# A change to a kernel

A Trainium2 kernel in raw Bass. Each change is traced through the code before it is run; then its result is given, and at the end why.

## The inputs

From the reference program:

~~~python
kernel_name = 'mk_flamingo_gated_d2_seqx_r4_1506d0'
~~~

The reference program's inputs, by name, type and shape:

~~~text
x: float32 [8, 256, 1024]
ctx_4096: float32 [8, 256, 1024]
g_xattn: float32 [2]
g_ffn: float32 [2]
L0_ffn_gate_w: float32 [16, 1024]
L0_ffn_u: float32 [1792, 1024]
L0_ffn_g: float32 [1792, 1024]
L0_ffn_d: float32 [1024, 1792]
L1_xattn_Wq: float32 [1024, 1024]
L1_xattn_bq: float32 [1024]
L1_xattn_Wk: float32 [1024, 1024]
L1_xattn_bk: float32 [1024]
L1_ffn_w_gate: float32 [512, 1024]
L1_ffn_s_wgate: float32 [512]
L1_ffn_w_up: float32 [512, 1024]
L1_ffn_s_wup: float32 [512]
L1_ffn_w_down: float32 [1024, 512]
L1_ffn_s_wdown: float32 [1024]
L1_ffn_inv_gate: float32 [1024]
L1_ffn_inv_up: float32 [1024]
L1_ffn_inv_inter: float32 [512]
~~~

## The kernel

This version passes the check below. Parts that the changes do not touch are left out, as marked.

~~~python
from contextlib import ExitStack, contextmanager
import numpy as np
import concourse.bass as bass
from concourse import mybir
from concourse.alu_op_type import AluOpType as ALU
F32 = mybir.dt.float32
F32R = mybir.dt.float32r
BF16 = mybir.dt.bfloat16
I32 = mybir.dt.int32
U32 = mybir.dt.uint32
ACT = mybir.ActivationFunctionType
AX_X = mybir.AxisListType.X
P = 128
B, L, D = 8, 256, 1024
TILES = B * L // P
KD = D // P
# ... lines 17 to 22 left out
    held = []
    def take(name):
        held.append(nc.alloc_semaphore(name=name))
# ... lines 26 to 36 left out
def at_least(eng, sem, n):
    if not isinstance(n, int) or n > 0:
        eng.wait_ge(sem, n)
# ... lines 40 to 61 left out
def lag_attention(nc, x, ctx, gate, tables, Wk, Wk_home, X, scales_after, produced):
    C = 512
    with ExitStack() as ctx_:
        def sb(name, shape, dt=F32):
            return ctx_.enter_context(nc.sbuf_tensor("la_" + name, shape, dt))
        held = ctx_.enter_context(phase_semaphores(nc, reuse=True))
        def sem(name):
            return held("la_" + name)
        bank = [ctx_.enter_context(nc.psum_tensor(f"la_bank{i}", [P, 512], F32)) for i in range(8)]
# ... lines 71 to 81 left out
        spare = sb("spare", [P, 1])
# ... lines 83 to 91 left out
        zeros = sb("zeros", [P, D])
        ident = sb("ident", [P, P])
# ... lines 94 to 103 left out
        names = """tab_in gate_in Wk_in zeroed filled consts added dchain
# ... lines 105 to 107 left out
        s = {n: sem(n) for n in names}
        norm = BatchScale(nc, ctx_, "first_ln")
        norm.signal_with(sem)
        scales_after.signal_with(sem)
        x_in = sem("x_in")
        v_in = [sem(f"v_in{h}") for h in range(2)]
# ... lines 114 to 116 left out
        def steps(eng, step):
            def one(u, b, h):
                def on(off):
                    if isinstance(u, int) and not 0 <= u + off < U:
                        return None
                    return u + off, b + (h + off) // 2, (h + off) % 2
                step(on, b + 2 if h == 1 and not (isinstance(b, int) and b + 2 >= B) else None)
            for u in range(-2, 2):
                one(u, u // 2, u % 2)
            with eng.Fori(1, B - 2) as b:
                one(2 * b, b, 0)
                one(2 * b + 1, b, 1)
            for u in range(U - 4, U + 1):
                one(u, u // 2, u % 2)
        @block.sync
        def _(sp):
            def load_x(b):
                at_least(sp, x_in, 16 * b)
                sp.dma_start(X[:, bass.ds(2 * b, 2), :], x[bass.ds(b, 1)].rearrange("o (j p) d -> p (o j) d", p=P)).then_inc(x_in, 16)
            def load_v(u, b, h):
                at_least(sp, s["spec_v2"], u - 1)
                src = ctx[bass.ds(b, 1), :, h * C:(h + 1) * C].rearrange("o (j p) c -> p (o j) c", p=P)
# ... lines 139 to 146 left out
            def fill(tile):
                sp.dma_start(produced[bass.ds(tile * P, P), :], zeros[:]).then_inc(s["filled"], 16)
            sp.wait_ge(s["zeroed"], 1)
            FEWEST = 2 * B * L // P
            with sp.Fori(1, B - 2) as b:
# ... lines 152 to 159 left out
            for tile in range(FEWEST + 2 * (B - 3), MAX_TILES):
                fill(tile)
            sp.wait_ge(s["filled"], 16 * (MAX_TILES - FEWEST))
            sp.wait_ge(s["Wk_in"], 16)
        @block.gpsimd
        def _(pool):
            pool.memset(ident[:], 1.0).then_inc(s["pchain"], 1)
            pool.wait_ge(s["pchain"], 1)
            pool.affine_select(out=ident[:], in_=ident[:], compare_op=ALU.is_equal, fill=0.0, base=0,
                               pattern=[[-1, P]], channel_multiplier=1).then_inc(s["consts"], 1)
            pool.memset(no_first[:], 1.0).then_inc(s["pchain"], 1)
            pool.wait_ge(s["pchain"], 2)
            pool.memset(no_first[0:1, :], 0.0).then_inc(s["consts"], 1)
# ... lines 173 to 176 left out
            def c_sums(u):
                at_least(pool, s["prods"], 4 * u + 2)
                at_least(pool, s["corr_pe"], 2 * u)
                pool.tensor_tensor(cs[:, 0, :], prod[:, 0, :], prod[:, 1, :], ALU.add).then_inc(s["sums"], 1)
                at_least(pool, s["prods"], 4 * u + 4)
                pool.tensor_tensor(cs[:, 1, :], prod[:, 2, :], prod[:, 3, :], ALU.subtract).then_inc(s["sums"], 1)
            def o_sum(u, i):
# ... lines 184 to 186 left out
                pool.tensor_tensor(osum[:, i, :], oprod[:, a, :], oprod[:, a + 1, :],
                                   ALU.add if i % 2 == 0 else ALU.subtract).then_inc(s["osums"], 1)
# ... lines 189 to 201 left out
        def _(act):
            act.wait_ge(s["gate_in"], 16)
            act.activation(tg[:], graw[:], ACT.Tanh).then_inc(s["tgd"], 1)
            act.wait_ge(s["consts"], 2)
            def normalise(u, b, h, j):
                at_least(act, s["spec_q"], u)
                tile = 2 * b + j
                xs = X[:, bass.ds(tile, 1), halfsl(h)]
                act.wait_ge(norm.ready, b + 1)
                scale, bias = norm.scale[:, bass.ds(tile, 1)], norm.shift[:, bass.ds(tile, 1)]
                act.activation(q_n[:, j, :], xs, ACT.Identity, scale=scale, bias=bias).then_inc(s["q_ready"], 1)
# ... lines 213 to 260 left out
        def _(dve):
# ... lines 262 to 274 left out
            def top_lags(u, between):
                def finish(c, part):
                    if c < 0:
                        return dve.memset(spare[:], 0.0)
# ... lines 279 to 286 left out
                for c in range(4):
# ... lines 288 to 292 left out
                    reached("top_chain")
                    dve.tensor_scalar(neg_max[:, c:c + 1], top[:, c, 0:1], -1.0, None, ALU.mult).then_inc(s["maxed"], 1)
                    count("top_chain", dve.match_replace(rest[:], top[:, c, 0:8], corr[:, c, :], LOWEST))
                    reached("top_chain")
                    count("top_chain", finish(c - 1, 1))
                    count("top_chain", dve.max(top[:, c, 8:16], rest[:]))
                    reached("top_chain")
                    count("top_chain", dve.tensor_copy(nextv[:, 0:TOPK - 8], top[:, c, 8:TOPK]))
                    reached("top_chain")
                    count("wdone", finish(c - 1, 2))
                    count("wdone2", dve.match_replace(rest[:], nextv[:], rest[:], LOWEST))
                    reached("wdone2")
                count("top_chain", finish(3, 0))
                reached("top_chain")
                count("top_chain", finish(3, 1))
                reached("top_chain")
# ... lines 309 to 314 left out
            def reached(name):
# ... lines 316 to 325 left out
            def add(u, b, h):
                at_least(dve, s["out_pe"], u + 1)
                for j in range(2):
                    xs = X[:, bass.ds(2 * b + j, 1), halfsl(h)]
                    i = dve.scalar_tensor_tensor(out=xs, in0=bank[4 + j][:].rearrange("p (a c) -> p a c", a=1), scalar=tg[:, 0:1], in1=xs, op0=ALU.mult, op1=ALU.add)
# ... lines 331 to 336 left out
            def step(on, due):
# ... lines 338 to 347 left out
                if before:
                    add(*before)
# ... lines 350 to 353 left out
                if due is not None:
                    dve.wait_ge(x_in, 16 * (due + 1))
                    norm.variance(dve, X, due)
                    norm.tables(dve, due)
            dve.wait_ge(x_in, 16)
# ... lines 359 to 362 left out
        def _(pe):
            pe.wait_ge(s["tab_in"], 16)
            pe.wait_ge(s["consts"], 1)
# ... lines 366 to 388 left out
                    o = bank[2 + c // 2][:, (c % 2) * L:(c % 2 + 1) * L]
                    for i in range(2):
                        m = full_product(pe, o, cs[:, i, cols], lag_t(i), i == 0, i == 1)
                    if c % 2:
                        m.then_inc(s["corr_pe"], 1)
            def turn_weights(u):
                at_least(pe, s["wdone"], 5 * u + 5)
                at_least(pe, s["oprods"], 8 * u)
                for j in range(2):
                    for c in range(4):
                        m = pe.transpose(bank[6 + j][:, c * P:(c + 1) * P], wt[:, c, j * P:(j + 1) * P], ident[:])
                m.then_inc(s["wtr"], 1)
            def weight_spectra(u):
                at_least(pe, s["wt_ready"], 2 * u + 2)
                at_least(pe, s["added"], u)
                for i in range(4):
                    for j in range(2):
                        m = full_product(pe, bank[4 + i][:], seq_t(j, i), wT[:, j, :], j == 0, j == 1)
                m.then_inc(s["wspec"], 1)
            def positions(u):
                at_least(pe, s["osums"], 4 * u + 4)
                for j in range(2):
                    for i in range(4):
                        m = full_product(pe, bank[4 + j][:], pos_t(i, j), osum[:, i, :], i == 0, i == 3)
                m.then_inc(s["out_pe"], 1)
            def step(on, due):
                before, now, after = on(-1), on(0), on(1)
                if after:
                    spectra(*after)
                if before:
                    positions(before[0])
                if now:
                    turn_weights(now[0])
                if after:
                    correlate(after[0])
                if now:
                    weight_spectra(now[0])
            steps(pe, step)
# ... lines 427 to 433 stand in the diff
        def sb(name, shape):
            return ctx.enter_context(nc.sbuf_tensor(f"{tag}_{name}", shape, F32))
        self.tag = tag
        self.stats = sb("stats", [P, 2, 2, 6])
        self.mv = sb("mv", [P, 2, 2])
        small = sb("small", [P, 5, 2])
        self.var, self.root, self.power, self.step, self.now = (small[:, i, :] for i in range(5))
        self.scale, self.shift = (sb(n, [P, TILES]) for n in ("scale", "shift"))
    def signal_with(self, sem):
        self.chain, self.var_ready, self.power_set, self.root_ready, self.ready = (
            sem(f"{self.tag}_{n}") for n in ("chain", "var_ready", "power_set", "root_ready", "ready"))
    def prepare(self, pool):
        pool.memset(self.power, -0.5).then_inc(self.power_set, 1)
    def on_pool(self, pool, b):
        if isinstance(b, int) and b == 0:
            pool.wait_ge(self.power_set, 1)
        pool.wait_ge(self.var_ready, b + 1)
        pool.tensor_tensor(self.root, self.var, self.power, ALU.pow).then_inc(self.root_ready, 1)
    def variance(self, dve, X, b):
        dve.memset(self.step, 0.0)
        for j in range(2):
            for g in range(2):
                x = X[:, bass.ds(2 * b + j, 1), g * 512:(g + 1) * 512].rearrange("p o d -> p (o d)")
                last = dve.bn_stats(self.stats[:, j, g, :], x)
        last.then_inc(self.chain, 1)
        dve.wait_ge(self.chain, self.LINKS * b + 1)
        dve.memset(self.step, 0.0)
        for j in range(2):
            last = dve.bn_aggr(self.mv[:, j, :], self.stats[:, j, :, :].rearrange("p a b -> p (a b)"))
        last.then_inc(self.chain, 1)
        dve.wait_ge(self.chain, self.LINKS * b + 2)
        dve.tensor_scalar(self.var, self.mv[:, :, 1], EPS, None, ALU.add).then_inc(self.var_ready, 1)
    def tables(self, dve, b):
        dve.wait_ge(self.root_ready, b + 1)
        dve.tensor_tensor(self.step, self.root, self.root, ALU.mult).then_inc(self.chain, 1)
        dve.wait_ge(self.chain, self.LINKS * b + 3)
        dve.tensor_tensor(self.step, self.step, self.var, ALU.mult).then_inc(self.chain, 1)
        dve.wait_ge(self.chain, self.LINKS * b + 4)
        dve.tensor_scalar(self.step, self.step, -0.5, 1.5, ALU.mult, ALU.add).then_inc(self.chain, 1)
# ... lines 473 to 475 left out
        dve.tensor_scalar(self.scale[:, bass.ds(2 * b, 2)], self.now, 1.0, None, ALU.mult)
        dve.scalar_tensor_tensor(out=self.shift[:, bass.ds(2 * b, 2)], in0=self.mv[:, :, 0], scalar=-1.0, in1=self.now,
                                 op0=ALU.mult, op1=ALU.mult).then_inc(self.ready, 1)
EARLY = 4
# ... lines 480 to 482 left out
def merged_product(pe, out, W, n):
    for k in range(KD):
        last = pe.matmul(out, W[1][:, k, (n // 2) * P:(n // 2 + 1) * P], W[0][:, k, (n % 2) * 512:(n % 2 + 1) * 512],
                         start=(k == 0), stop=(k == KD - 1))
    return last
def route(nc, gate_wT, X, norm, normal, token_of, token, place, slots, weights, first_tile, Wq, W, M32, bq, bk,
          shift, key_bias, constant):
    with ExitStack() as ctx:
        def sb(name, shape, dt=F32):
            return ctx.enter_context(nc.sbuf_tensor("rt_" + name, shape, dt))
        held = ctx.enter_context(phase_semaphores(nc))
        def sem(name):
            return held("rt_" + name)
        RING = 4
        bank = [ctx.enter_context(nc.psum_tensor(f"rt_bank{i}", [P, 512], F32)) for i in range(8)]
        xn = sb("xn", [P, RING, D])
        xnT = [sb(f"xnT{i}", [P, KD, P]) for i in range(2)]
        gw = sb("gw", [P, KD, EXPERTS])
        ident = sb("ident", [P, P])
        before = sb("before", [P, P])
# ... lines 503 to 518 left out
        no_token = sb("no_token", [P, ROW_TILES], I32)
# ... lines 520 to 522 left out
        by_bias = sb("by_bias", [P, 2, D])
        key_sum = sb("key_sum", [P, KD])
        names = "gw_in consts turned xnT_act xnT_dve logits one xn_ready chain sums_pe slots_ready ex_ready gap_ready no_token no_list placed b_in wq_in dot by_bias columns key_sum key_hi m_pe m_out".split()
        s = {n: sem(n) for n in names}
        stored = [sem(f"stored{i}") for i in range(RING)]
        block = ctx.enter_context(nc.Block())
        @block.sync
        def _(sp):
# ... lines 531 to 535 left out
            for t in range(TILES):
                if t == TILES // 2:
                    sp.dma_start(W[1][:], Wq.rearrange("(k p) n -> p k n", p=P)).then_inc(s["wq_in"], 16)
                sp.wait_ge(s["xn_ready"], t + 1)
                sp.dma_start(normal[t * P:(t + 1) * P, :], xn[:, t % RING, :]).then_inc(stored[t % RING], 16)
# ... lines 541 to 543 left out
        def _(pool):
            pool.memset(ones[:], 1.0).then_inc(s["one"], 1)
            pool.wait_ge(s["one"], 1)
            pool.affine_select(out=ident[:], in_=ones[:], compare_op=ALU.is_equal, fill=0.0, base=0,
                               pattern=[[-1, P]], channel_multiplier=1).then_inc(s["consts"], 1)
            pool.affine_select(out=before[:], in_=ones[:], compare_op=ALU.is_gt, fill=0.0, base=0,
                               pattern=[[1, P]], channel_multiplier=-1).then_inc(s["consts"], 1)
            pool.iota(expert_i[:], pattern=[[1, EXPERTS]], base=0, channel_multiplier=0,
                      allow_small_or_imprecise_dtypes=True).then_inc(s["consts"], 1)
            pool.iota(token[:], pattern=[[P, TILES]], base=0, channel_multiplier=1).then_inc(s["one"], 1)
# ... lines 554 to 556 left out
        def _(act):
            def normalise(t):
                if t >= RING:
                    act.wait_ge(s["turned"], t - RING + 1)
# ... lines 561 to 565 left out
            for t in range(TILES):
                if t + 2 < TILES:
                    normalise(t + 2)
                act.wait_ge(s["turned"], t + 1)
# ... lines 570 to 574 left out
            for n in range(EARLY):
                act.wait_ge(s["m_pe"], n + 1)
# ... lines 577 to 581 left out
        def _(dve):
# ... lines 583 to 586 left out
            dve.tensor_reduce(b_sum[:], bb[:], AX_X, ALU.add).then_inc(s["dot"], 1)
            def weigh(v, k):
                w, factor, total = W[v][:, k, :], b_raw[:, v, k:k + 1], by_bias[:, v, :]
                if k == 0:
                    made = dve.tensor_scalar(total, w, factor, None, ALU.mult)
                else:
                    dve.wait_ge(s["by_bias"], KD * v + k)
                    made = dve.scalar_tensor_tensor(out=total, in0=w, scalar=factor, in1=total, op0=ALU.mult, op1=ALU.add)
                made.then_inc(s["by_bias"], 1)
            for t in range(TILES):
                if t >= TILES - KD:
                    weigh(0, t - (TILES - KD))
                dve.wait_ge(s["turned"], t + 1)
# ... lines 600 to 618 left out
            dve.wait_ge(s["consts"], 3)
# ... lines 620 to 624 left out
            dve.tensor_tensor(both[:], is_k[0][:], is_k[1][:], ALU.add).then_inc(s["chain"], 1)
            n += 1
            dve.wait_ge(s["ex_ready"], 1)
            link(dve.tensor_scalar(weights[:, :, 0], gap[:], 1.0, None, ALU.add))
# ... lines 629 to 634 left out
            for t in range(TILES):
                link(dve.tensor_tensor(earlier[:, t + 1, :], earlier[:, t, :], column_sum[:, t, :], ALU.add))
            link(dve.tensor_scalar(tiles[:], earlier[:, TILES, :], (P - 1) / 2, 1.0 / P, ALU.add, ALU.mult))
            link(dve.tensor_scalar(tiles[:], tiles[:], MAGIC, MAGIC, ALU.add, ALU.subtract))
            link(dve.tensor_scalar(tiles[:], tiles[:], 1.0, None, ALU.max))
            link(dve.memset(tiles_at[:, 0:1], 0.0))
            for e in range(EXPERTS):
                link(dve.tensor_tensor(tiles_at[:, e + 1:e + 2], tiles_at[:, e:e + 1], tiles[:, e:e + 1], ALU.add))
            dve.tensor_copy(first_tile[:], tiles_at[:])
            link(dve.tensor_tensor(rank[:], rank[:], earlier[:, 0:TILES, :], ALU.add))
            link(dve.scalar_tensor_tensor(out=rank[:], in0=tiles_at[:, 0:EXPERTS].unsqueeze(1).broadcast_to([P, TILES, EXPERTS]),
                                          scalar=float(P), in1=rank[:], op0=ALU.mult, op1=ALU.add))
            for k in range(2):
                link(dve.tensor_tensor(is_k[k][:], is_k[k][:], rank[:], ALU.mult))
                link(dve.tensor_reduce(slot_f[:, :, k], is_k[k][:], AX_X, ALU.add))
# ... lines 650 to 653 left out
            link(dve.tensor_scalar(place[:], place[:], ROW_TILES, None, ALU.mult))
            dve.tensor_tensor(place[:], place[:], place_tile[:], ALU.add).then_inc(s["placed"], 1)
# ... lines 656 to 665 left out
        def _(pe):
            pe.wait_ge(s["consts"], 3)
            pe.wait_ge(s["gw_in"], 16)
            def turn(t, k):
                return pe.transpose(bank[2 * (t % 2) + k // 4][:, (k % 4) * P:(k % 4 + 1) * P],
                                    xn[:, t % RING, k * P:(k + 1) * P], ident[:])
# ... lines 672 to 676 left out
            for t in range(2):
# ... lines 678 to 680 left out
                m.then_inc(s["turned"], 1)
            for t in range(TILES):
                pe.wait_ge(s["xnT_act"], t + 1)
                pe.wait_ge(s["xnT_dve"], t + 1)
                if t + 2 < TILES:
                    pe.wait_ge(s["xn_ready"], t + 3)
                for k in range(KD):
                    if t + 2 < TILES:
                        m = turn(t + 2, k)
                        if k == KD - 1:
                            m.then_inc(s["turned"], 1)
                    m = pe.matmul(bank[4][:, t * EXPERTS:(t + 1) * EXPERTS], xnT[t % 2][:, k, :], gw[:, k, :],
                                  start=(k == 0), stop=(k == KD - 1))
                m.then_inc(s["logits"], 1)
            pe.wait_ge(s["xnT_act"], TILES)
            pe.wait_ge(s["xnT_dve"], TILES)
            pe.wait_ge(s["wq_in"], 16)
            for n in range(EARLY):
                if n == SUMS_AT:
                    sums()
                at_least(pe, s["m_out"], n - 3)
                merged_product(pe, bank[n % 4][:], W, n).then_inc(s["m_pe"], 1)
            pe.wait_ge(s["by_bias"], 2 * KD)
            pe.wait_ge(s["dot"], 2)
            for v in range(2):
                for i in range(KD):
                    pe.matmul(bank[7][:, v * KD + i:v * KD + i + 1], by_bias[:, v, i * P:(i + 1) * P], ones[:, 0:1], start=True, stop=True)
            pe.matmul(bank[7][:, 2 * KD:2 * KD + 1], ones[:], b_sum[:], start=True, stop=True).then_inc(s["columns"], 1)
def experts(nc, gate_up, down, normal, token_of, token, place, produced, first_tile, W, M32):
    with ExitStack() as ctx:
        held = ctx.enter_context(phase_semaphores(nc))
        def sb(name, shape, dt=F32):
            return ctx.enter_context(nc.sbuf_tensor("ex_" + name, shape, dt))
        def sem(name):
            return held("ex_" + name)
        bank = [ctx.enter_context(nc.psum_tensor(f"ex_bank{i}", [P, 512], F32)) for i in range(8)]
        SLOTS = 3
        merged_bank = [6, 7, 4, 5]
# ... lines 719 to 737 stand in the diff
            return [eng.value_load(first_tile[0:1, e + i:e + i + 1], min_val=i, max_val=MAX_TILES) for i in range(2)]
        @block.sync
        def _(sp):
            sp.nop().then_inc(s["y_st"], 16)
            def load(e):
                slot = e % SLOTS
                sp.dma_start(gu[:, slot, :], gate_up[e]).then_inc(w_in[slot], 16)
                sp.dma_start(dn[:, slot, :], down[e]).then_inc(w_in[slot], 16)
            for e in range(SLOTS):
                load(e)
            sp.wait_ge(s["scattered"], 32 * TILES)
            sp.dma_start(listed[:], token_of.rearrange("(p t) o -> p (t o)", p=P)).then_inc(s["list_in"], 16)
            for e in range(EXPERTS):
                lo, hi = bounds(sp, e)
                with sp.Fori(lo, hi) as g:
                    row = sp.snap(g * P)
                    sp.wait_ge(s["y_dve"], g + 2)
                    sp.dma_start(produced[bass.ds(row, P), :], y[:]).then_inc(s["y_st"], 16)
                if e + SLOTS < EXPERTS:
                    load(e + SLOTS)
            sp.wait_ge(s["all_stored"], 1)
        @block.gpsimd
        def _(pool):
            pool.memset(ident[:], 1.0).then_inc(s["one"], 1)
            pool.wait_ge(s["one"], 1)
            pool.affine_select(out=ident[:], in_=ident[:], compare_op=ALU.is_equal, fill=0.0, base=0,
                               pattern=[[-1, P]], channel_multiplier=1).then_inc(s["consts"], 1)
            for t in range(TILES):
# ... lines 766 to 789 stand in the diff
            def rows_out(g):
                act.wait_ge(s["turned"], 2 * g + 1)
                if not isinstance(g, int):
                    act.wait_ge(s["gu_half"], g)
                act.activation(xT[:, 0:4, :].rearrange("p a b -> p (a b)"), bank[2][:], ACT.Copy).then_inc(s["xT_act"], 1)
            for n in range(EARLY, 2 * KD):
                act.wait_ge(s["m_pe"], n - EARLY + 1)
                act.activation(merged_part(M32, n), bank[merged_bank[n % 4]][:], ACT.Copy).then_inc(s["m_out"], 1)
            rows_out(0)
            total = act.value_load(first_tile[0:1, EXPERTS:EXPERTS + 1], min_val=1, max_val=MAX_TILES)
            with act.Fori(0, total) as g:
                act.wait_ge(s["gu_done"], g + 1)
                act.activation(sg, bank[0][:, 0:INTER], ACT.Silu).then_inc(s["silu_done"], 1)
                rows_out(g + 1)
                act.wait_ge(s["h_turned"], g + 1)
                act.activation(hT, bank[1][0:INTER, 0:P], ACT.Copy).then_inc(s["hT_ready"], 1)
                act.wait_ge(s["down_done"], g + 1)
                act.wait_ge(s["y_st"], 16 * g + 16)
                act.activation(y[:, 0:512], bank[4][:], ACT.Copy).then_inc(s["y_act"], 1)
            act.wait_ge(s["y_st"], total * 16 + 16)
            act.activation(silu_then_turned[:, 0:1], ident[:, 0:1], ACT.Copy).then_inc(s["all_stored"], 1)
        @block.vector
        def _(dve):
            dve.nop().then_inc(s["y_dve"], 1)
            def rows_out(g):
                dve.wait_ge(s["turned"], 2 * g + 2)
                if not isinstance(g, int):
                    dve.wait_ge(s["gu_done"], g)
                dve.tensor_copy(xT[:, 4:8, :].rearrange("p a b -> p (a b)"), bank[3][:]).then_inc(s["xT_dve"], 1)
            rows_out(0)
            total = dve.value_load(first_tile[0:1, EXPERTS:EXPERTS + 1], min_val=1, max_val=MAX_TILES)
            with dve.Fori(0, total) as g:
                dve.wait_ge(s["silu_done"], g + 1)
                dve.tensor_tensor(hid[:], sg, bank[0][:, INTER:UP_COLS], ALU.mult).then_inc(s["hid_done"], 1)
                rows_out(g + 1)
                dve.wait_ge(s["down_done"], g + 1)
                dve.wait_ge(s["y_act"], g + 2)
                dve.tensor_copy(y[:, 512:1024], bank[5][:]).then_inc(s["y_dve"], 1)
        @block.tensor
# ... lines 829 to 837 stand in the diff
                at_least(pe, s["m_out"], n - EARLY - 3)
                merged_product(pe, bank[merged_bank[n % 4]][:], W, n).then_inc(s["m_pe"], 1)
            pe.wait_ge(s["m_out"], 2 * KD - EARLY)
            turn(0)
            for e in range(EXPERTS):
                slot = e % SLOTS
                lo, hi = bounds(pe, e)
                pe.wait_ge(w_in[slot], 32 * (e // SLOTS + 1))
                with pe.Fori(lo, hi) as g:
                    pe.wait_ge(s["xT_act"], g + 1)
                    for k in range(KD):
                        if k == 4:
                            pe.wait_ge(s["xT_dve"], g + 1)
                        m = pe.matmul(bank[0][:, 0:UP_COLS], xT[:, k, :], gu[:, slot, k * UP_COLS:(k + 1) * UP_COLS], start=(k == 0), stop=(k == KD - 1))
                        if k == KD // 2 - 1:
                            m.then_inc(s["gu_half"], 1)
                    m.then_inc(s["gu_done"], 1)
                    turn(g + 1)
                    pe.wait_ge(s["hid_done"], g + 1)
                    pe.transpose(bank[1][0:INTER, 0:P], hid[:], ident[:]).then_inc(s["h_turned"], 1)
                    pe.wait_ge(s["hT_ready"], g + 1)
                    pe.wait_ge(s["y_act"], g + 1)
                    pe.wait_ge(s["y_dve"], g + 1)
                    for i in range(2):
                        m = pe.matmul(bank[4 + i][:], hT, dn[:, slot, i * 512:(i + 1) * 512], start=True, stop=True)
                    m.then_inc(s["down_done"], 1)
SCORE_SCALE = float(D) ** -0.5
def context_attention(nc, produced, slots, weights, ffn_gate, features, features_T, M32, M, shift, key_bias, constant, gate, X,
                      after):
    with ExitStack() as ctx:
        def sb(name, shape, dt=F32):
            return ctx.enter_context(nc.sbuf_tensor("xa_" + name, shape, dt))
        def pair(name, shape):
            return [sb(name + "_hi", shape, F32R), sb(name + "_lo", shape, F32R)]
        held = ctx.enter_context(phase_semaphores(nc, reuse=True))
        def sem(name):
            return held("xa_" + name)
        bank = [ctx.enter_context(nc.psum_tensor(f"xa_bank{i}", [P, 512], F32)) for i in range(8)]
        norm = BatchScale(nc, ctx, "ln")
        norm.signal_with(sem)
        after.signal_with(sem)
        got = [sb(f"got{i}", [P, D]) for i in range(2)]
# ... lines 880 to 884 left out
        spare, nought = (small_u[:, i:i + 1] for i in (2, 3))
        AHEAD = 4
        xn = sb("xn", [P, 2, D])
# ... lines 888 to 890 left out
        f = sb("f", [P, 2, D])
        pT = sb("pT", [P, 2, L])
        prob = xn[:, 0, 0:2 * L].rearrange("p (j l) -> p j l", j=2)
        ident = sb("ident", [P, P])
# ... lines 895 to 898 left out
        names = """gate_in consts one tg_done xn_ready turned xT_hi xT_lo a_pe a_out s_pe maxed exped p_turned pT_out
                   out_pe added nought at combined row_gate row_pe row_hi row_lo ones m_hi m_lo fT_in f_in chain gains""".split()
        s = {n: sem(n) for n in names}
        arrived = [sem(f"arrived{i}") for i in range(2)]
# ... lines 903 to 905 left out
        def batches(eng, step):
            step(0, False, True, True, True)
            step(1, True, True, True, True)
            with eng.Fori(2, B - 2) as b:
# ... lines 910 to 914 left out
        def _(sp):
            sp.dma_start(tg, column(gate, 1)).then_inc(s["gate_in"], 16)
            sp.dma_start(tg_ffn, column(ffn_gate, 0)).then_inc(s["gate_in"], 16)
            def step(b, before, now, more, two):
                if now:
                    at_least(sp, s["s_pe"], KD * b)
                    sp.dma_start(fT[:], features_T[bass.ds(b, 1)].rearrange("o (k p) t -> p (o k) t", p=P)).then_inc(s["fT_in"], 16)
                    at_least(sp, s["out_pe"], 4 * b)
                    sp.dma_start(f[:], features[bass.ds(b, 1)].rearrange("o (j p) d -> p (o j) d", p=P)).then_inc(s["f_in"], 16)
            batches(sp, step)
        @block.gpsimd
        def _(pool):
            pool.memset(nought, 0).then_inc(s["nought"], 1)
            pool.wait_ge(s["nought"], 1)
            def gather(b, i):
                n = 4 * b + i
                at_least(pool, s["combined"], n - 1)
                pool.tensor_tensor(at[i % 2], slots[:].rearrange("p t k -> p (t k)")[:, bass.ds(n, 1)], nought, ALU.add).then_inc(s["at"], 1)
                pool.wait_ge(s["at"], 2 * n + 1)
                pool.tensor_tensor(spare, nought, nought, ALU.add).then_inc(s["at"], 1)
                pool.indirect_dma_start(out=got[i % 2][:], out_offset=None, in_=produced,
                                        in_offset=bass.IndirectOffsetOnAxis(ap=at[i % 2], axis=0)).then_inc(arrived[i % 2], 16)
            gather(0, 0)
            gather(0, 1)
            pool.memset(ident[:], 1.0).then_inc(s["one"], 1)
            pool.wait_ge(s["one"], 1)
            pool.affine_select(out=ident[:], in_=ident[:], compare_op=ALU.is_equal, fill=0.0, base=0,
                               pattern=[[-1, P]], channel_multiplier=1).then_inc(s["consts"], 1)
# ... lines 943 to 949 left out
            gather(0, 2)
            merged_low(1)
            gather(0, 3)
            merged_low(2)
            gather(1, 0)
            merged_low(3)
            gather(1, 1)
# ... lines 957 to 959 left out
            gather(1, 2)
            merged_low(6)
            gather(1, 3)
            merged_low(7)
            def step(b, before, now, more, two):
                if two:
                    gather(b + 2, 0)
                    gather(b + 2, 1)
                if more:
                    norm.on_pool(pool, b + 1)
                if two:
                    gather(b + 2, 2)
                if before:
                    after.on_pool(pool, b - 1)
                if two:
                    gather(b + 2, 3)
            batches(pool, step)
        @block.scalar
        def _(act):
# ... lines 979 to 984 left out
            act.wait_ge(s["consts"], 1)
            act.wait_ge(s["row_gate"], 2)
            act.activation(ones[:], ident[0:2, 0:2], ACT.Identity, scale=0.0, bias=1.0).then_inc(s["ones"], 1)
            def normalise(b):
                for j in range(2):
# ... lines 990 to 993 left out
                    act.activation(xn[:, j, :], X[:, bass.ds(tile, 1), :], ACT.Identity, scale=norm.scale[:, bass.ds(tile, 1)],
                                   bias=norm.shift[:, bass.ds(tile, 1)]).then_inc(s["xn_ready"], 1)
            def rows_high(b):
                for i in range(4):
                    act.wait_ge(s["turned"], 2 * b + i // 2 + 1)
# ... lines 999 to 1005 left out
            def step(b, before, now, more, two):
                if before:
                    act.wait_ge(s["turned"], 2 * b + 2) if now else None
# ... lines 1009 to 1031 left out
        def _(dve):
# ... lines 1033 to 1036 left out
            def combine(b, i):
                n = 4 * b + i
                dve.wait_ge(arrived[i % 2], 16 * (2 * b + i // 2 + 1))
                at_least(dve, s["combined"], n)
                x = X[:, bass.ds(2 * b + i // 2, 1), :].rearrange("p o d -> p (o d)")
                dve.scalar_tensor_tensor(out=x, in0=got[i % 2][:], scalar=row_gate[:, bass.ds(n, 1)], in1=x,
                                         op0=ALU.mult, op1=ALU.add).then_inc(s["combined"], 1)
# ... lines 1044 to 1058 left out
            def step(b, before, now, more, two):
# ... lines 1060 to 1066 left out
                if now:
                    dve.wait_ge(s["row_hi"], b + 1)
                    dve.scalar_tensor_tensor(out=row[1][:], in0=row_bank, scalar=half_constant,
                                             in1=row[0][:].bitcast(F32), op0=ALU.add, op1=ALU.subtract).then_inc(s["row_lo"], 1)
                if before:
                    dve.wait_ge(s["exped"], 2 * b)
                    dve.tensor_reduce(row_sum, prob, AX_X, ALU.add).then_inc(s["gains"], 1)
# ... lines 1074 to 1084 left out
                if before:
                    for i in range(4):
                        j, h = i // 2, i % 2
                        dve.wait_ge(s["out_pe"], 4 * (b - 1) + i + 1)
                        x = X[:, bass.ds(2 * (b - 1) + j, 1), h * 512:(h + 1) * 512].rearrange("p o d -> p (o d)")
                        dve.scalar_tensor_tensor(out=x, in0=bank[turned_bank[i]][:], scalar=row_gain[:, j:j + 1], in1=x,
                                                 op0=ALU.mult, op1=ALU.add).then_inc(s["added"], 1)
# ... lines 1092 to 1106 left out
        def _(pe):
            pe.wait_ge(s["consts"], 1)
            pe.wait_ge(s["ones"], 1)
            def turn(b):
                at_least(pe, s["added"], 4 * (b - 1))
                at_least(pe, s["row_lo"], b)
                for j in range(2):
                    pe.wait_ge(s["xn_ready"], 2 * b + j + 1)
                    for k in range(KD):
                        mm = pe.transpose(bank[turned_bank[2 * j + k // 4]][:, (k % 4) * P:(k % 4 + 1) * P],
                                          xn[:, j, k * P:(k + 1) * P], ident[:])
                    mm.then_inc(s["turned"], 1)
# ... lines 1119 to 1125 left out
            def a_block(b, m):
                at_least(pe, s["a_out"], KD * b + m - 1)
                if isinstance(b, int) and b == 0:
# ... lines 1129 to 1155 left out
            def step(b, before, now, more, two):
# ... lines 1157 to 1159 left out
                if before:
                    pe.wait_ge(s["exped"], 2 * b)
                    for j in range(2):
                        for i in range(2):
                            mm = pe.transpose(bank[4][:, i * L + j * P:i * L + (j + 1) * P], prob[:, j, i * P:(i + 1) * P], ident[:])
# ... lines 1165 to 1185 left out
def quantised_ffn(nc, w_gate_T, w_up_T, w_down_T, s_gate, s_up, s_down, inv_gate, inv_up, inv_inter, gate, X, norm, out):
    KH = HIDDEN // P
    with ExitStack() as ctx:
        def sb(name, shape, dt=F32):
            return ctx.enter_context(nc.sbuf_tensor("qf_" + name, shape, dt))
        held = ctx.enter_context(phase_semaphores(nc))
        def sem(name):
            return held("qf_" + name)
        bank = [ctx.enter_context(nc.psum_tensor(f"qf_bank{i}", [P, 512], F32)) for i in range(8)]
        raw = sb("raw", [P, 2, KD * HIDDEN])
        w_g, w_u, w_d = (sb(n, [P, KD * HIDDEN], BF16) for n in ("w_g", "w_u", "w_d"))
        smooth = [sb("smooth_g", [P, D]), sb("smooth_u", [P, D])]
        smooth_h = sb("smooth_h", [P, HIDDEN])
        scale_w = [sb("scale_wg", [P, HIDDEN]), sb("scale_wu", [P, HIDDEN])]
        scale_d = sb("scale_wd", [P, D])
        tg = sb("tg", [P, 1])
        ident = sb("ident", [P, P])
        minus_magic = sb("minus_magic", [P, 1])
        plus_magic = sb("plus_magic", [P, 1])
        xf = sb("xf", [P, D], BF16)
        xs = [sb("xs_g", [P, D]), sb("xs_u", [P, D])]
        xq = [sb("xq_g", [P, D]), sb("xq_u", [P, D])]
# ... lines 1208 to 1217 left out
        y = sb("y", [P, D])
        final = sb("final", [P, D])
        names = """w_cast gate_in scale_d_ready one consts tg_done xf_ready xg_ready xu_ready chain scale_ready magic_x turned_g turned_u q_ready gate_pe up_pe gated silu up hidden hidden_b hs hchain scale_h magic_h
                   turned_h qh_ready down_pe y_ready added stored""".split()
        s = {n: sem(n) for n in names}
        w_in = [sem(f"w_in{i}") for i in range(2)]
        vec_in = [sem(f"vec_in{i}") for i in range(6)]
# ... lines 1225 to 1227 left out
        def pipeline(eng, step):
            def one(t):
                step(lambda off: t + off if not isinstance(t, int) or 0 <= t + off < TILES else None)
            for t in range(-3, 3):
                one(t)
            with eng.Fori(3, TILES - 3) as t:
                one(t)
            for t in range(TILES - 3, TILES + 2):
                one(t)
        def tile_of(tensor, t):
            return tensor[:, bass.ds(t, 1), :].rearrange("p o d -> p (o d)")
        @block.sync
        def _(sp):
# ... lines 1241 to 1256 left out
            with sp.Fori(0, TILES) as t:
                sp.wait_ge(s["added"], t + 1)
                sp.dma_start(ov[bass.ds(t, 1)].rearrange("o p d -> p (o d)"), final[:]).then_inc(s["stored"], 16)
            sp.wait_ge(s["stored"], 16 * TILES)
        @block.gpsimd
        def _(pool):
            pool.memset(minus_magic[:], -MAGIC).then_inc(s["consts"], 1)
            pool.memset(plus_magic[:], MAGIC).then_inc(s["consts"], 1)
            pool.memset(ident[:], 1.0).then_inc(s["one"], 1)
            pool.wait_ge(s["one"], 1)
            pool.affine_select(out=ident[:], in_=ident[:], compare_op=ALU.is_equal, fill=0.0, base=0,
                               pattern=[[-1, P]], channel_multiplier=1).then_inc(s["consts"], 1)
            pool.wait_ge(vec_in[0], 16)
            pool.wait_ge(vec_in[1], 16)
            def step(on):
                a, m, e = on(2), on(0), on(-2)
                if a is not None:
                    for i, ready in enumerate(("xg_ready", "xu_ready")):
                        pool.wait_ge(s["xf_ready"], a + 1)
                        at_least(pool, s["magic_x"], 2 * (a - 1) + i + 1 if not (isinstance(a, int) and a == 0) else 0)
                        pool.tensor_tensor(xs[i][:], xf[:], smooth[i][:], ALU.mult).then_inc(s[ready], 1)
                if e is not None:
                    pool.wait_ge(s["y_ready"], 2 * e + 2)
                    at_least(pool, s["stored"], 16 * e)
                    pool.tensor_tensor(final[:], y[:], tile_of(X, e), ALU.add).then_inc(s["added"], 1)
                if m is not None:
                    if isinstance(m, int) and m == 0:
# ... lines 1284 to 1289 left out
        def _(act):
            act.wait_ge(s["gate_in"], 16)
            act.activation(tg[:], tg[:], ACT.Tanh).then_inc(s["tg_done"], 1)
            act.wait_ge(s["consts"], 3)
# ... lines 1294 to 1296 left out
            def step(on):
                a, f, m, d = on(3), on(1), on(0), on(-1)
                if isinstance(m, int) and m == 0:
                    cast(0)
                    cast(1)
                if isinstance(d, int) and d == 0:
                    cast(2)
                if f is not None:
                    for i in range(2):
                        act.wait_ge(s["scale_ready"], f + 1)
                        at_least(act, s[("turned_g", "turned_u")[i]], f)
                        act.activation(xq[i][:], xs[i][:], ACT.Identity, scale=inv_x[:, i:i + 1], bias=plus_magic[:, 0:1]).then_inc(s["magic_x"], 1)
# ... lines 1309 to 1325 left out
                if a is not None:
                    at_least(act, s["xg_ready"], a)
                    at_least(act, s["xu_ready"], a)
                    act.activation(xf[:], tile_of(X, a), ACT.Identity,
                                   scale=norm.scale[:, bass.ds(a, 1)], bias=norm.shift[:, bass.ds(a, 1)]).then_inc(s["xf_ready"], 1)
            pipeline(act, step)
        @block.vector
        def _(dve):
            def step(on):
                a, m, e = on(2), on(0), on(-2)
                if isinstance(m, int) and m == 0:
                    dve.wait_ge(vec_in[2], 16)
                    dve.wait_ge(vec_in[3], 16)
                if isinstance(e, int) and e == 0:
# ... lines 1340 to 1343 left out
                if e is not None:
                    for i in range(2):
                        dve.wait_ge(s["down_pe"], 2 * e + i + 1)
                        at_least(dve, s["added"], e)
                        dve.scalar_tensor_tensor(out=y[:, i * 512:(i + 1) * 512], in0=bank[7 - i][:], scalar=scale_h[:, bass.ds(e, 1)],
                                                 in1=scale_d[:, i * 512:(i + 1) * 512], op0=ALU.mult, op1=ALU.mult).then_inc(s["y_ready"], 1)
                if m is not None:
                    dve.wait_ge(s["gate_pe"], m + 1)
                    dve.scalar_tensor_tensor(out=gated[:], in0=bank[4][:], scalar=scale_x[:, bass.ds(m, 1), 0],
                                             in1=scale_w[0][:], op0=ALU.mult, op1=ALU.mult).then_inc(s["gated"], 1)
                if m is not None:
                    dve.wait_ge(s["up_pe"], m + 1)
                    dve.scalar_tensor_tensor(out=up[:], in0=bank[5][:], scalar=scale_x[:, bass.ds(m, 1), 1],
# ... lines 1357 to 1363 left out
                if a is not None:
                    for i, ready in enumerate(("xg_ready", "xu_ready")):
                        dve.wait_ge(s[ready], a + 1)
                        dve.tensor_reduce(peak[:, i:i + 1], xs[i][:], AX_X, ALU.max, apply_absolute_value=True).then_inc(s["chain"], 1)
                    dve.wait_ge(s["chain"], 3 * a + 2)
                    dve.tensor_scalar(scale_x[:, bass.ds(a, 1), :].rearrange("p o c -> p (o c)"), peak[:], 1.0 / QMAX, 1e-8, ALU.mult, ALU.max)
# ... lines 1370 to 1372 left out
                if m is not None:
# ... lines 1374 to 1376 left out
                    dve.tensor_scalar(scale_h[:, bass.ds(m, 1)], peak_h[:], 1.0 / QMAX, 1e-8, ALU.mult, ALU.max)
# ... lines 1378 to 1382 left out
        def _(pe):
            pe.wait_ge(s["consts"], 3)
            def step(on):
                f, m, d = on(1), on(0), on(-1)
                if isinstance(m, int) and m == 0:
                    pe.wait_ge(s["w_cast"], 2)
                if isinstance(d, int) and d == 0:
# ... lines 1390 to 1397 left out
                if d is not None:
                    pe.wait_ge(s["magic_h"], d + 1)
                    at_least(pe, s["y_ready"], 2 * d)
                    for k in range(KH):
                        mm = pe.transpose(bank[6][:, k * P:(k + 1) * P], hq[:, k * P:(k + 1) * P], ident[:])
                    mm.then_inc(s["turned_h"], 1)
                if f is not None:
                    for i, name in enumerate("gu"):
                        pe.wait_ge(s["magic_x"], 2 * f + i + 1)
                        at_least(pe, s["q_ready"], 4 * f)
                        for k in range(KD):
                            mm = pe.transpose(bank[2 * i + k // 4][:, (k % 4) * P:(k % 4 + 1) * P], xq[i][:, k * P:(k + 1) * P], ident[:])
                        mm.then_inc(s["turned_" + name], 1)
                if d is not None:
                    pe.wait_ge(s["qh_ready"], d + 1)
                    for i in range(2):
                        for k in range(KH):
                            mm = pe.matmul(bank[7 - i][:], q_h[:, k, :], w_d[:, k * D + i * 512:k * D + (i + 1) * 512],
# ... lines 1416 to 1418 left out
OUTPUT = (B, L, D)
def build(nc, x, ctx, ctx_T, g_xattn, g_ffn, router_T, gate_up, down, Wq, bq, Wk, bk, w_gate_T, w_up_T, w_down_T,
          s_gate, s_up, s_down, inv_gate, inv_up, inv_inter, tables, out):
    normal = nc.dram_tensor("normal", (TILES * P, D), F32, kind="Internal").ap()
    token_of = nc.dram_tensor("token_of", (P * ROW_TILES, 1), I32, kind="Internal").ap()
    produced = nc.dram_tensor("produced", (MAX_TILES * P, D), F32, kind="Internal").ap()
    with ExitStack() as stack:
        def sb(name, shape, dt=F32):
            return stack.enter_context(nc.sbuf_tensor(name, shape, dt))
# ... lines 1428 to 1430 left out
        X = sb("X", [P, TILES, D])
        running = BatchScale(nc, stack, "running_ln")
        with ExitStack() as projection:
            def with_guest(name, guest):
                at = -(-nc.sbuf_base // 32) * 32
                owner = projection.enter_context(nc.sbuf_tensor(name, [P, KD, D], F32R))
                return owner, nc.alloc_sbuf_tensor_at(guest, [P, KD, D], F32, offset=at)
# ... lines 1438 to 1442 left out
            first_tile = projection.enter_context(nc.sbuf_tensor("first_tile", [P, EXPERTS + 1], I32))
            with ExitStack() as lists:
                token = lists.enter_context(nc.sbuf_tensor("token", [P, TILES], I32))
                place = lists.enter_context(nc.sbuf_tensor("place", [P, TILES * 2], U32))
                W = [Wk_home, lists.enter_context(nc.sbuf_tensor("Wq", [P, KD, D], F32))]
                route(nc, router_T, X, running, normal, token_of, token, place, slots, weights, first_tile, Wq, W, M32, bq, bk,
                      shift, key_bias, constant)
                experts(nc, gate_up, down, normal, token_of, token, place, produced, first_tile, W, M32)
            context_attention(nc, produced, slots, weights, g_ffn, ctx, ctx_T, M32, [M_hi, M_lo], shift, key_bias, constant, g_xattn, X, running)
        quantised_ffn(nc, w_gate_T, w_up_T, w_down_T, s_gate, s_up, s_down, inv_gate, inv_up, inv_inter, g_ffn, X, running, out)
def kernel(**inputs):
# ... lines 1454 to 1461 left out
    laid_out = {
# ... lines 1463 to 1465 left out
        "down": a["L0_ffn_d"].reshape(D, EXPERTS, INTER).transpose(1, 2, 0),
# ... lines 1467 to 1480 left out
~~~

## The check

Each version is built for the chip and then run in the instruction-level simulator with its race detector on. The run must end, and the outputs must be finite and agree with the reference within bounds. A version can fail by a data race, a semaphore race, a deadlock, NaN or inf, wrong values, a read of memory that it has not written, or a refusal by the build. The simulator fills memory that was never written with NaN and refuses most reads of bytes that still belong to an earlier tile. The race detector takes semaphore waits and drains, with what follows from them, as order. Queue order serves between TensorE's matmuls and transposes, except in the row-tile case below; on another engine it does not order a compute instruction's write after an earlier compute instruction's read, whatever the distance. It also counts as data races, when nothing orders them, two engines on one PSUM bank and 32-partition quadrant, reads included; two matmuls from different row tiles of one tiling mode into one bank and quadrant; and two Pool instructions in which different Q7 cores both read or both write the same 16 partitions, the cores being counted from each operand's start partition. A wait on an engine's compute instruction covers its earlier compute instructions. Most reads of SBUF or PSUM bytes last written under another tensor's name are refused, padding included.

## Change 1, to the kernel above

~~~diff
--- before.py
+++ after.py
@@ -427,7 +427,7 @@
 EXPERTS, INTER = 16, 112
 UP_COLS = 2 * INTER
 MAX_TILES = 2 * B * L // P + EXPERTS
-ROW_TILES = MAX_TILES + 2
+ROW_TILES = MAX_TILES + 4
 class BatchScale:
     LINKS = 6
     def __init__(self, nc, ctx, tag):
@@ -719,19 +719,20 @@
         gu = sb("gu", [P, SLOTS, KD * UP_COLS])
         dn = sb("dn", [INTER, SLOTS, D])
         listed = sb("listed", [P, ROW_TILES], I32)
-        current = sb("current", [P, 1], I32)
+        current = sb("current", [P, 2], I32)
         nought = sb("nought", [P, 1], I32)
         spare = sb("spare", [P, 1], I32)
-        xr = sb("xr", [P, D])
+        xr = sb("xr", [P, 2, D])
         xT = sb("xT", [P, KD, P])
         silu_then_turned = sb("silu_then_turned", [P, P])
         sg, hT = silu_then_turned[:, 0:INTER], silu_then_turned[0:INTER, :]
         hid = sb("hid", [P, INTER])
-        y = sb("y", [P, D])
+        y = W[1][:, 0, :]
         ident = sb("ident", [P, P])
-        names = """one consts current list_in x_in turned xT_act xT_dve gu_half gu_done silu_done hid_done h_turned hT_ready down_done
+        names = """one consts current list_in rows_ready turned xT_act xT_dve gu_half gu_done silu_done hid_done h_turned hT_ready down_done
                    m_pe m_out y_act y_dve y_st all_stored scattered""".split()
         s = {n: sem(n) for n in names}
+        arrived = [sem(f"arrived{i}") for i in range(2)]
         w_in = [sem(f"w_in{i}") for i in range(SLOTS)]
         block = ctx.enter_context(nc.Block())
         def bounds(eng, e):
@@ -766,24 +767,37 @@
                 for k in range(2):
                     pool.indirect_dma_start(out=token_of, out_offset=bass.IndirectOffsetOnAxis(ap=place[:, 2 * t + k:2 * t + k + 1], axis=0),
                                             in_=token[:, t:t + 1], in_offset=None).then_inc(s["scattered"], 16)
-            def gather(g):
-                pool.tensor_tensor(current[:], listed[:, bass.ds(g, 1)], nought[:], ALU.add).then_inc(s["current"], 1)
-                pool.wait_ge(s["current"], 2 * g + 1)
+            made = [0]
+            def gather(g, half):
+                made[0] += 2
+                if isinstance(g, int):
+                    reached = made[0] - 1
+                else:
+                    reached = 2 * g + 1
+                pool.tensor_tensor(current[:, half:half + 1], listed[:, bass.ds(g, 1)], nought[:], ALU.add).then_inc(s["current"], 1)
+                pool.wait_ge(s["current"], reached)
                 pool.tensor_tensor(spare[:], nought[:], nought[:], ALU.add).then_inc(s["current"], 1)
-                pool.indirect_dma_start(out=xr[:], out_offset=None, in_=normal,
-                                        in_offset=bass.IndirectOffsetOnAxis(ap=current[:, 0:1], axis=0)).then_inc(s["x_in"], 16)
+                pool.indirect_dma_start(out=xr[:, half, :], out_offset=None, in_=normal,
+                                        in_offset=bass.IndirectOffsetOnAxis(ap=current[:, half:half + 1], axis=0)).then_inc(arrived[half], 16)
+            def landed(g, half, n):
+                pool.wait_ge(arrived[half], 16 * n)
+                pool.tensor_tensor(spare[:], nought[:], nought[:], ALU.add).then_inc(s["rows_ready"], 1)
             pool.memset(nought[:], 0).then_inc(s["one"], 1)
             pool.wait_ge(s["one"], 2)
             pool.wait_ge(s["list_in"], 16)
-            gather(0)
-            pool.wait_ge(s["turned"], 2)
-            gather(1)
+            gather(0, 0)
+            gather(1, 1)
+            landed(0, 0, 1)
             total = pool.value_load(first_tile[0:1, EXPERTS:EXPERTS + 1], min_val=1, max_val=MAX_TILES)
-            with pool.Fori(0, total) as g:
+            with pool.Fori(0, total, 2) as g:
+                pool.wait_ge(s["turned"], 2 * g + 2)
+                gather(g + 2, 0)
+                landed(g + 1, 1, g // 2 + 1)
                 pool.wait_ge(s["turned"], 2 * g + 4)
-                gather(g + 2)
-            pool.wait_ge(s["x_in"], total * 16 + 32)
-            pool.tensor_tensor(current[:], nought[:], nought[:], ALU.add)
+                gather(g + 3, 1)
+                landed(g + 2, 0, g // 2 + 2)
+            pool.wait_ge(arrived[1], ((total + 1) // 2) * 16 + 16)
+            pool.tensor_tensor(spare[:], nought[:], nought[:], ALU.add)
         @block.scalar
         def _(act):
             act.nop().then_inc(s["y_act"], 1)
@@ -829,9 +843,11 @@
         def _(pe):
             pe.wait_ge(s["consts"], 1)
             def turn(g):
-                pe.wait_ge(s["x_in"], g * 16 + 16)
+                pe.wait_ge(s["rows_ready"], g + 1)
+                half = g % 2
                 for k in range(KD):
-                    m = pe.transpose(bank[2 + k // 4][:, (k % 4) * P:(k % 4 + 1) * P], xr[:, k * P:(k + 1) * P], ident[:])
+                    m = pe.transpose(bank[2 + k // 4][:, (k % 4) * P:(k % 4 + 1) * P],
+                                     xr[:, bass.ds(half, 1), k * P:(k + 1) * P].rearrange("p o c -> p (o c)"), ident[:])
                     if k % 4 == 3:
                         m.then_inc(s["turned"], 1)
             for n in range(EARLY, 2 * KD):
~~~

### Trace

1. The hunks in order.
 - `ROW_TILES` goes from 48 + 2 = 50 to 52. It sizes `listed`, `no_token`, DRAM `token_of` and the factor in `place`.
 - In `experts`, `current` becomes [P, 2] and `xr` becomes [P, 2, D]. `y` becomes the view `W[1][:, 0, :]`. Semaphore `x_in` gives way to `rows_ready` and `arrived[0..1]`.
 - Pool: `gather(g, half)`, new `landed`, a loop of step 2, and a new closing wait.
 - PE: `turn` waits on `rows_ready` and reads `xr` at `g % 2`.

2. List size. The loop reads `listed[:, bass.ds(g, 1)]` with an argument up to g + 3. For total = 48 the last g is 46, so column 49. For total = 47 the last g is again 46. Even a bound of g = 47 gives column 50, below 52. `token_of` is (P * ROW_TILES, 1), and `place[:], ROW_TILES` uses the same name, so writer and reader agree on the layout. `no_token` has ROW_TILES columns; the DMA storing it is left out. The printed shapes grow together.

3. Space. `xr` adds 4 KiB per partition and the old `y` gave back 4 KiB. The other growth is a few bytes.

4. Does `y` overwrite Wq while it is needed? Readers of `W[1]` in this phase are the merged products n = 4..15 on PE, issued before `turn(0)`. ACT writes y only after `act.wait_ge(s["down_done"], g + 1)`, and DVE after the same count. `down_done` sits on a later PE matmul, and a wait on it covers the earlier PE work. DVE's `weigh` reads belong to the earlier `route` block. Closed.

5. Name and life of y. Wq lives in `lists`, which encloses `experts`. `y[:]` is read by the SP DMA after `wait_ge(s["y_dve"], g + 2)`. The nop gives 1, so g + 2 means g + 1 DVE writes, and each followed `y_act` >= g + 2. All 1024 columns are written under Wq's name before that DMA. The next ACT write waits for `y_st` 16g + 16, where the SP nop supplied the first 16, so g earlier stores have finished. DVE follows ACT. It is a float32 2-D view of 128 partitions, legal for all three.

6. Semaphore `current`. `gather(0, 0)`: `made` = 2, reached 1. `gather(1, 1)`: reached 3. In the loop g is no int, so reached is 2(g + 2) + 1: 5 at g = 0, then 7 for g + 3, then 9 at g = 2. Each gather adds two, so the value increment of gather n is number 2n + 1. The counts fit, and the increments all come from Pool in sequence.

7. May `current[:, half]` be rewritten while its DMA still reads it? Half 0 is rewritten by `gather(2, 0)`, after `landed(0, 0, 1)` waited for `arrived[0]` >= 16. Half 1 is rewritten by `gather(3, 1)`, after `landed(1, 1, 1)`. At g = 2, `gather(4, 0)` follows `landed(2, 0, 2)` with 32. Closed each time.

8. May a gather overwrite rows still being turned? `gather(g + 2, 0)` waits for `turned` >= 2g + 2. Each turn adds two, so turn(g) is done. `gather(g + 3, 1)` waits for 2g + 4, hence turn(g + 1). Since g is even, the halves match `g % 2` on PE.

9. Can `arrived` be met by the wrong DMA? The Trainium skill's DMA page warns that two DMAs in flight on one semaphore can fill each other's count. At `landed(g + 1, 1, g // 2 + 1)`, half 1 has exactly g/2 + 1 gathers issued; g = 0 gives 16 and g = 2 gives 32. At `landed(g + 2, 0, g // 2 + 2)`, half 0 has g/2 + 2 issued. Every wait asks for the full issued total, so no mixing occurs.

10. `rows_ready` to PE. `landed` waits for the DMA, then its tensor_tensor increments. turn(g) waits for g + 1. Landed order is 0, 1, 2, 3, ..., one each, so count g + 1 means rows g arrived. The chain DMA, Pool wait, Pool instruction, PE wait is a real order.

11. Deadlock by hand. Pool gathers 0 and 1, then lands 0. PE finishes the products and does turn(0): `turned` = 2. Pool gathers 2 and lands 1, giving `rows_ready` 2. PE at g = 0 does turn(1): `turned` = 4. Pool gathers 3 and lands 2, and so on. Total even, 40: last g = 38, needs `turned` 80, supplied by turn(39). It lands row 40, which turn(40) needs. Total odd, 39: last g = 38, needs 80, and turns 0..39 give 80. It lands 39, needed by turn(39), before that second wait. Row 40 is landed without a reader. No cycle, provided a stepped loop ends once g reaches or passes the bound.

12. Closing wait. Half 1 gets 1 + ceil(total/2) gathers. `((total + 1) // 2) * 16 + 16` is that number times 16: 336 for 40 and 336 for 39. Half 0's last gather is awaited by the last `landed`. Both match.

13. `spare`. Passing gathers separated its writes: `wait current >= 2g + 1` covers the previous `spare` write. Now `landed` writes `spare` with no wait after the gather's own write, for instance after `gather(1, 1)`, as `arrived[0]` says nothing about it. Is that a race? Nothing reads `spare`. Both writes start at partition 0, so each Q7 core writes its own 16 partitions in both, and the GPSIMD page of the Trainium skill has a core take the next instruction only after its own share. The check names a write after an earlier read, and different cores on the same partitions; neither fits. It leaves two ordered writes by one core unlisted, so some risk stays.

14. Reads of `nought` are reads only, on the same cores. Its memset is awaited by `wait_ge(s["one"], 2)`.

15. Register operands. `g // 2`, `(total + 1) // 2` and `g % 2` act on register expressions, and PE gets a register-held start for float32 data in `xr`. The access keeps 128 partitions in dim 0 and a 128-element run, which is legal in form. The Trainium skill does not say how the expressions are lowered. This rests on the builder and is no printed fault.

16. PSUM is untouched: turn still writes banks 2 and 3, guarded by `xT_act` and `xT_dve` at g + 1 before turn(g + 1).

17. Weighing. Every count fits for even and odd totals. The riskiest new access is the gather into a half of `xr` that PE may be reading, closed by `pool.wait_ge(s["turned"], 2 * g + 2)` and its 2g + 4 twin. What remains is the back-to-back `spare` writes, first as a possible data race, and the register division and modulo. The forecast is a pass.

Verdict before the run: it passes the check (chance of passing: 75 in 100).

### Result

The version was refused by the build.

~~~text
AssertionError: a register-held lhsT / LDWEIGHTS address is not supported with float32 operands
  line 1466, in build: experts(nc, gate_up, down, normal, token_of, token, place, produced, first_tile, W, M32)
  line 842, in experts: @block.tensor
  line 871, in _: turn(g + 1)
  line 849, in turn: m = pe.transpose(bank[2 + k // 4][:, (k % 4) * P:(k % 4 + 1) * P],
~~~

## Trying a fix

The message refuses a register-held lhsT address with float32 operands, at line 849 in `turn`, reached from `turn(g + 1)` at line 871. There `g` is the register of `pe.Fori(lo, hi)`, so the change's `half = g % 2` and `bass.ds(half, 1)` give the float32 `xr` operand of `pe.transpose` a register-held start. The output bank and `ident` are static, so `xr` is that operand. Step 15 took this form as legal. A repair must give PE a fixed address while gathers keep two halves. Each expert's start is a register, so unrolling PE by two cannot fix the parity. Pool knows `half` at build time and already runs an instruction in `landed`; it can copy the rows to one fixed place. `W[1][:, 1, :]` needs no new space, once the merged products have read it.

~~~diff
--- before.py
+++ after.py
@@ -729,4 +729,5 @@
         hid = sb("hid", [P, INTER])
         y = W[1][:, 0, :]
+        rows = W[1][:, 1, :]
         ident = sb("ident", [P, P])
         names = """one consts current list_in rows_ready turned xT_act xT_dve gu_half gu_done silu_done hid_done h_turned hT_ready down_done
@@ -782,5 +783,5 @@
             def landed(g, half, n):
                 pool.wait_ge(arrived[half], 16 * n)
-                pool.tensor_tensor(spare[:], nought[:], nought[:], ALU.add).then_inc(s["rows_ready"], 1)
+                pool.tensor_copy(rows, xr[:, half, :]).then_inc(s["rows_ready"], 1)
             pool.memset(nought[:], 0).then_inc(s["one"], 1)
             pool.wait_ge(s["one"], 2)
@@ -788,4 +789,5 @@
             gather(0, 0)
             gather(1, 1)
+            pool.wait_ge(s["m_pe"], 2 * KD - EARLY)
             landed(0, 0, 1)
             total = pool.value_load(first_tile[0:1, EXPERTS:EXPERTS + 1], min_val=1, max_val=MAX_TILES)
@@ -798,5 +800,5 @@
                 landed(g + 2, 0, g // 2 + 2)
             pool.wait_ge(arrived[1], ((total + 1) // 2) * 16 + 16)
-            pool.tensor_tensor(spare[:], nought[:], nought[:], ALU.add)
+            pool.tensor_tensor(current[:, 0:1], nought[:], nought[:], ALU.add)
         @block.scalar
         def _(act):
@@ -845,8 +847,7 @@
             def turn(g):
                 pe.wait_ge(s["rows_ready"], g + 1)
-                half = g % 2
                 for k in range(KD):
                     m = pe.transpose(bank[2 + k // 4][:, (k % 4) * P:(k % 4 + 1) * P],
-                                     xr[:, bass.ds(half, 1), k * P:(k + 1) * P].rearrange("p o c -> p (o c)"), ident[:])
+                                     rows[:, k * P:(k + 1) * P], ident[:])
                     if k % 4 == 3:
                         m.then_inc(s["turned"], 1)
~~~

PE now transposes from a static address. The first copy waits for `m_pe` 12, all merged products here; later copies follow `turned` 2g + 2 or 2g + 4, so the previous turn has read `rows`. The same waits imply that the copy has read a half before it is gathered again. The closing write uses an awaited column of `current`. Risks are the stepped loop's end at an odd total and register division; a pass is likely. Chance of passing: 80 in 100.

The patched version passed the check.

The run confirms that the build accepts the static `rows` operand and that the check passes; the patched version was not run on a chip. The patch cures the fault for the check and keeps the two gather halves. It gives up the transpose straight from `xr`: a Pool copy now stands between one `turn` and the next. No run tested the changed closing write alone. The printed code shows no other place to mend.

## Why change 1 failed

The rule comes from the build's message: a float32 stationary operand needs a fixed address. The Trainium skill's TensorE page gives a transpose as `out = in.T @ identity`, so the rows being turned take the `lhsT` side. Before the change that operand was `xr[:, k * P:(k + 1) * P]`, fixed on every trip, and `turn(0)` with its Python integer stayed legal even after it.

On a chip. The build refuses this version, so no program exists and nothing reaches a chip.

The trace in hindsight. Step 15 went wrong. It saw that "PE gets a register-held start for float32 data in `xr`" and called it "legal in form" after checking only partitions and run length. It never asked which role the operand has.

The printed kernel offered a comparison: the float32 left operands in its printed PE code, such as `xT[:, k, :]`, `hid[:]` and `hT`, have fixed addresses. That shows the operand was new in kind, though the rule itself comes from the message.

Step 13's doubt about back-to-back `spare` writes was not settled. The build stopped first, and in the patched version `landed` writes `rows` and the closing instruction writes `current[:, 0:1]`, so those writes were never run. The counts for `arrived`, `current` and `turned` recount correctly, including 336 for totals 39 and 40.

To carry over. When a change, such as a double buffer, puts a register into the address of a PE operand, find whether that operand is `lhsT` (the input of a transpose is) and what its dtype is. A float32 `lhsT` needs a fixed address, even when the integer call before the loop builds.
